# A change to a kernel

A Trainium2 kernel in raw Bass. Each change is traced through the code before it is run; then its result is given, and at the end why.

## The inputs

From the reference program:

~~~python
kernel_name = 'mk_xattn_ffn_d1_seqx_r2_b52df1'
~~~

The reference program's inputs, by name, type and shape:

~~~text
x: float32 [2, 1024, 2048]
pos_BxS: int32 [2, 1024]
ctx_1024: float32 [2, 2048, 512]
L0_xattn_attn_read_w: float32 [512, 3, 4]
L0_xattn_attn_read_g: float32 [1536]
L0_xattn_attn_read_b: float32 [1536]
L0_xattn_qkv_w: float32 [3, 512, 512]
L0_xattn_attn_wod_w: float32 [520, 512]
L0_xattn_attn_wab_w: float32 [112, 512]
L0_xattn_attn_wab_b: float32 [112]
L0_xattn_attn_du_w: float32 [512, 8]
L0_xattn_attn_du_b: float32 [512]
L0_xattn_mlp_read_w: float32 [512, 2, 4]
L0_xattn_mlp_read_g: float32 [1024]
L0_xattn_mlp_read_b: float32 [1024]
L0_xattn_mlp_wod_w: float32 [520, 2048]
L0_xattn_mlp_wab_w: float32 [112, 2048]
L0_xattn_mlp_wab_b: float32 [112]
L0_xattn_mlp_du_w: float32 [512, 8]
L0_xattn_mlp_du_b: float32 [512]
L0_ffn_A: float32 [8, 16, 2048]
L0_ffn_B: float32 [8, 2048, 16]
L0_ffn_Wr: float32 [8, 2048]
L0_ffn_br: float32 [8]
~~~

## The kernel

This version passes the check below. Parts that the changes do not touch are left out, as marked.

~~~python
from contextlib import ExitStack
import numpy as np
import concourse.bass as bass
from concourse import mybir
F32 = mybir.dt.float32
F32R = mybir.dt.float32r
BF16 = mybir.dt.bfloat16
I32 = mybir.dt.int32
ALU = mybir.AluOpType
ACT = mybir.ActivationFunctionType
AX_X = mybir.AxisListType.X
P = 128
B, L, D = 2, 1024, 2048
H, C = 512, 4
NH = 16
HD = H // NH
HALF = HD // 2
# ... lines 18 to 24 left out
T = B * L
NT = T // P
TPB = L // P
BLK = 512
TB = BLK // P
NBLK = T // BLK
# ... lines 31 to 34 left out
HCH = H // P
# ... lines 36 to 40 left out
RD1, RD2 = 3, 2
# ... lines 42 to 157 left out
    def wait_ge(self, sem, value):
        if value > self.met.get(sem.name, 0):
            self.met[sem.name] = value
            self.e.wait_ge(sem, value)
class Steps:
    def __init__(self, sem):
        self.sem, self.n = sem, 0
    def then_inc(self, instruction):
        self.n += 1
        instruction.then_inc(self.sem, 1)
        return self.n
class Ring:
    def __init__(self, banks, emptied, counts=None):
        self.banks, self.sems, self.turn, self.table = banks, emptied, 0, {}
# ... lines 172 to 180 left out
    def sem(self, key):
        return self.sems[self.table[key][0]]
    def before(self, key):
        return self.table[key][1]
    def emptied(self, key):
        return self.table[key][1] + self.table[key][2]
def program(nc, x, xT, pos, inv_freq, ident_in, causal_in, spread_in,
# ... lines 188 to 190 left out
    with ExitStack() as ctx:
        def sem(name):
            return ctx.enter_context(nc.semaphore(name))
        def sems(name, n):
            return [sem(f"{name}{k}") for k in range(n)]
        ps = ctx.enter_context(nc.psum_tensor("ps", [P, 8, 512], F32))
        def dram(name, shape, dt=F32):
            return nc.dram_tensor(name, shape, dt, kind="Internal").ap()
        rope_d = dram("rope_tables", [2, HALF, T])
        qk_d = dram("qk_split", [B, 2, NH, 2, 2, HALF, L])
# ... lines 201 to 205 left out
        v_d = dram("values", [B, P, TPB, H])
        base = (nc.sbuf_base + 31) // 32 * 32
        top = nc.sbuf_usable_end
        place = [base]
        def sb(name, shape, dt=F32):
            size = int(np.prod(shape[1:])) * (2 if dt == BF16 else 4)
            size = (size + 31) // 32 * 32
            assert place[0] + size <= top, (name, place[0] + size - top)
            t = nc.alloc_sbuf_tensor_at(name, shape, dt, offset=place[0])
            place[0] += size
            return t
        def move(dst, src):
            dst, src = (a.bitcast(F32) if a.dtype == F32R else a for a in (dst, src))
            return nc.sync.dma_start(dst, src)
        V, S, G = nc.vector, nc.scalar, nc.gpsimd
        pe, act, dve, pool, sp = (Engine(e) for e in (nc.tensor, nc.scalar, nc.vector, nc.gpsimd, nc.sync))
        dve_own, act_own, pool_own = (Steps(sem(n)) for n in ("dve_own", "act_own", "pool_own"))
        ident = sb("ident", [P, P])
        mhalf = sb("mhalf", [P, 4])
        rstd1 = sb("rstd1", [P, NT])
# ... lines 226 to 248 stand in the diff
        p_my = sb("p_ymoments", [P, 2, RD1, 2])
        p_sc = sb("p_yscale", [P, 2, 4, RD1])
# ... lines 251 to 268 stand in the diff
        rinv = sb("a_rowinv", [P, 4 * TB])
        rb = sb("a_rowinv_wide", [P, 4 * TB, HD])
        rT = sb("a_rowinv_T", [P, BLK])
        a_oT = [sb(f"a_oT{i}", [P, BLK]) for i in range(2)]
        a_pT = [sb(f"a_pT{i}", [P, 4 * TB * BLK]) for i in range(PTR)]
        w_raw = [sb(f"a_w_raw{i}", [P, HCH * P]) for i in range(2)]
        w_two = [sb(f"a_w_two{i}", [P, 2, HCH * P], F32R) for i in range(2)]
        attend_end = place[0]
        NW = 5
        win, w2, w2s = [], [], []
        for k in range(NW):
            start = place[0]
            win.append(sb(f"m_win{k}", [P, 2, HCH, P], F32R))
            end, place[0] = place[0], start
# ... lines 283 to 309 left out
        place[0] = start
# ... lines 311 to 313 left out
        place[0] = keep
# ... lines 315 to 341 left out
        hT_end, place[0] = place[0], hT_place
        hT_lo = sb("m_hT_lo", [P, MCH, BLK], F32R)
        place[0] = hT_end
        assert place[0] <= attend_end, place[0] - attend_end
        f_oT = [oTt[:, :, :]]
        for k, start, end in ((2, yhi_place, hT_place), (3, hT_place, attend_end)):
# ... lines 348 to 355 left out
            g1.append(sb(f"m_first_gate{k}", [P, 4, NA]))
            dlT.append(sb(f"m_first_lowT{k}", [P, P]))
            assert place[0] <= end
        place[0] = y2_place
        hs += [sb(f"m_last_hs{k}", [P, D]) for k in range(2)]
        assert place[0] <= y2_end
        place[0] = yhi_place
        m_x.append(sb("m_last_x", [P, D]))
        ident_loaded = sem("ident_loaded")
        memsets_done, tables_ready = sem("memsets_done"), sem("tables_ready")
        MHALF, ONES1, ZEROS = 1, 2, 2
        READ1, WSUM, WQ, MASKS, READ2, ASUM = 3, 4, 5, 7, 8, 9
        sums_mm = sem("sums_mm")
        emptied = sems("bank_emptied", 8)
# ... lines 370 to 376 stand in the diff
        var1_ready, rstd1_ready, read1_mm, z_ready = (
            sem(n) for n in ("var1_ready", "rstd1_ready", "read1_mm", "z_ready"))
        yvar1_ready, yrstd1_ready, yscale1_ready, y1_ready, turn1_mm = (
            sem(n) for n in ("yvar1_ready", "yrstd1_ready", "yscale1_ready", "y1_ready", "turn1_mm"))
        angles_ready, sines_ready, rope_stored = (
# ... lines 382 to 388 stand in the diff
        inv_ready, wide_ready, wide_turned, o_ready = (
            sem(n) for n in ("inv_ready", "wide_ready", "wide_turned", "o_ready"))
        oT_stored = sems("oT_stored", 2)
        raw_loaded, two_stored, two_ready = sems("raw_loaded", 4), sems("two_stored", 3), sem("two_ready")
        const2_loaded, rep2_loaded = (sem(n) for n in ("const2_loaded", "rep2_loaded"))
        oT_loaded, hs_loaded, mx_loaded = sems("oT_loaded", 4), sems("hs_loaded", 6), sems("mx_loaded", 2)
        hs_stored, out_stored = sems("hs_stored", 4), sems("out_stored", 6)
# ... lines 396 to 400 left out
        quarter_used = sems("quarter_used", 2)
# ... lines 402 to 405 left out
        wt_loaded = sems("wt_loaded", NW)
        mlp_mm, wod2_mm = sem("mlp_mm"), sem("wod2_mm")
        hhi_ready, hlo_ready = sem("hhi_ready"), sem("hlo_ready")
        eA_loaded, eB_loaded = sem("eA_loaded"), sem("eB_loaded")
        emean_ready = sem("emean_ready")
# ... lines 411 to 424 stand in the diff
            for n in range(3):
                pe.wait_ge(tables_ready, n + 1)
                nc.tensor.matmul(ps[:, 4 + n, :], ones1[:, :], flat[:, 512 * n:512 * n + 512],
                                 start=True, stop=True).then_inc(sums_mm, 1)
            zw = RD1 * HPC
            def read(i):
                b = read_bank(i)
                pe.wait_ge(xT_loaded[i % 2], 16 * (i // 2 + 1))
                if b:
                    pe.wait_ge(tables_ready, WSUM)
                pe.wait_ge(z_ready, i - 1 if i <= TB else i)
                for j in range(DCH):
# ... lines 437 to 445 stand in the diff
                    b, i = 4 + k % 4, blk * TB + q
# ... lines 447 to 498 stand in the diff
        def project_dve():
            n48 = DCH * RD1
            dve.wait_ge(rep1_loaded, 32)
            each = n48 // 3
            for n in range(3):
                V.tensor_tensor(read1[:, :, :, :].rearrange("p a b c -> p (a b) c")[:, each * n:each * n + each, :],
                                wrep1[:, each * n:each * n + each].unsqueeze(2).broadcast_to([P, each, HPC]),
                                p_spread[:, :].unsqueeze(1).broadcast_to([P, each, HPC]),
                                ALU.mult).then_inc(tables_ready, 1)
            zw = RD1 * HPC
            def read_a(i):
                s = i % 2
                dve.wait_ge(x_loaded[s], 16 * (i // 2 + 1))
# ... lines 512 to 519 left out
                dve_own.then_inc(V.tensor_scalar(negm1[:, i:i + 1], p_mv[:, s, 0:1], -1.0, None, ALU.mult))
                V.tensor_scalar(p_mv[:, s, 2:3], p_mv[:, s, 1:2], EPS, None, ALU.add).then_inc(var1_ready, 1)
            def centre(i):
# ... lines 523 to 525 left out
                dve.wait_ge(y1_ready, RD1 * (i - 1))
# ... lines 527 to 530 left out
                V.scalar_tensor_tensor(
# ... lines 532 to 534 left out
                    op0=ALU.mult, op1=ALU.add).then_inc(z_ready, 1)
            def moments(i):
# ... lines 537 to 545 left out
                n = dve_own.then_inc(V.tensor_tensor(p_mv[:, s, 3:4], rstd1[:, i:i + 1], rstd1[:, i:i + 1], ALU.mult))
                dve_own.then_inc(V.tensor_tensor(nmr1[:, i:i + 1], rstd1[:, i:i + 1], negm1[:, i:i + 1], ALU.mult))
                dve.wait_ge(dve_own.sem, n)
                V.tensor_scalar(p_sc[:, s, 0, :], p_my[:, s, :, 1], p_mv[:, s, 3:4], EPS,
                                ALU.mult, ALU.add).then_inc(yvar1_ready, 1)
            def scales(i):
                s = i % 2
                dve.wait_ge(yrstd1_ready, i + 1)
                n = dve_own.then_inc(V.tensor_scalar(p_sc[:, s, 2, :], p_sc[:, s, 1, :], rstd1[:, i:i + 1], None, ALU.mult))
                dve.wait_ge(dve_own.sem, n)
                V.scalar_tensor_tensor(out=p_sc[:, s, 3, :], in0=p_my[:, s, :, 0], scalar=-1.0, in1=p_sc[:, s, 2, :],
                                       op0=ALU.mult, op1=ALU.mult).then_inc(yscale1_ready, 1)
            def read_b(i):
                centre(i)
                moments(i)
# ... lines 561 to 579 stand in the diff
                dve_own.then_inc(V.tensor_tensor(rt[:, s, 1, :], ps[:, b2, :], sn_, ALU.mult))
                V.tensor_tensor(rt[:, s, 2, :], ps[:, b2, :], cs, ALU.mult).then_inc(emptied[b2], 1)
            def rotary_tables():
                TWO_PI = 2 * np.pi
                C1 = 6.28125
                C2 = float(np.float32(np.floor((TWO_PI - C1) * 2 ** 21) / 2 ** 21))
                C3 = float(np.float32(TWO_PI - C1 - C2))
# ... lines 587 to 589 left out
                n = dve_own.then_inc(V.tensor_copy(ang[:, :], posi[:, :]))
                dve.wait_ge(dve_own.sem, n)
                n = dve_own.then_inc(V.tensor_scalar(ang[:, :], ang[:, :], invf[:, 0:1], None, ALU.mult))
                dve.wait_ge(dve_own.sem, n)
                n = dve_own.then_inc(V.tensor_scalar(kk[:, :], ang[:, :], 1.0 / TWO_PI, MAGIC, ALU.mult, ALU.add))
                dve.wait_ge(dve_own.sem, n)
                n = dve_own.then_inc(V.tensor_scalar(kk[:, :], kk[:, :], MAGIC, None, ALU.subtract))
# ... lines 597 to 601 left out
                n = dve_own.then_inc(V.tensor_scalar(sn[:, 0, :], ang[:, :], float(np.pi / 2), None, ALU.add))
                dve.wait_ge(dve_own.sem, n)
                n = dve_own.then_inc(V.tensor_scalar(kk[:, :], sn[:, 0, :], PI, -TWO_PI, ALU.is_gt, ALU.mult))
                dve.wait_ge(dve_own.sem, n)
                n = dve_own.then_inc(V.tensor_tensor(sn[:, 0, :], sn[:, 0, :], kk[:, :], ALU.add))
                dve.wait_ge(dve_own.sem, n)
                dve_own.then_inc(V.tensor_scalar(sn[:, 0, :], sn[:, 0, :], PI, -PI, ALU.min, ALU.max))
                V.tensor_scalar(sn[:, 1, :], ang[:, :], PI, -PI, ALU.min, ALU.max).then_inc(angles_ready, 1)
            rotary_tables()
            dve.wait_ge(sums_mm, 3)
            V.tensor_copy(wsum[:, :], ps[:, 4:7, :].rearrange("p a b -> p (a b)")).then_inc(tables_ready, 1)
            read_a(0)
            dve.wait_ge(tables_ready, WSUM)
            for i in range(TB):
                centre(i)
                if i:
# ... lines 618 to 627 stand in the diff
                    V.tensor_copy(identb[:, :], ident[:, :]).then_inc(tables_ready, 1)
                    dve.wait_ge(causal_loaded, 16)
                    V.tensor_copy(causalb[:, :], cf[:, :]).then_inc(tables_ready, 1)
                for step in range(12):
                    if step < 8 and step % 2:
                        rope(blk, step // 2)
                    if blk + 1 < NBLK and step in READ_AT:
                        t, part = READ_AT[step]
                        (read_b if part else read_a)((blk + 1) * TB + t)
                if blk + 1 < NBLK:
                    turn(blk + 1)
        def project_act():
            nc.scalar.dma_start(invf[:, :], inv_freq).then_inc(rope_in_loaded, 16)
            nc.scalar.dma_start(posi[:, :], pos).then_inc(rope_in_loaded, 16)
# ... lines 642 to 648 stand in the diff
                act.wait_ge(rstd1_ready, i - 1)
                act.wait_ge(act_own.sem, act_own.n)
                S.activation(spare, p_x[s][:, :], ACT.Identity, accum_out=m[:, 0:1]).then_inc(total1_ready, 1)
            def squares(i):
                s, m = i % 2, p_mv[:, i % 2, :]
                act.wait_ge(negm1_ready, i)
                act_own.then_inc(S.activation(spare, p_x[s][:, :], ACT.Square, bias=negm1[:, i:i + 1],
                                              accum_out=m[:, 1:2]))
                act.wait_ge(act_own.sem, act_own.n)
                S.activation(m[:, 2:3], m[:, 1:2], ACT.Copy, scale=1.0 / D, bias=EPS).then_inc(x_summed[s], 1)
            def read_b(i):
                s = i % 2
                act.wait_ge(yscale1_ready, i + 1)
                if i >= YR:
                    act.wait_ge(turn1_mm, 12 * ((i - YR) // TB + 1))
                for o in range(RD1):
# ... lines 665 to 688 stand in the diff
            read_b(0)
            squares(2)
            total(3)
            read_b(1)
            squares(3)
# ... lines 694 to 702 stand in the diff
                        values(blk, step - 8)
# ... lines 704 to 710 stand in the diff
            pool.wait_ge(memsets_done, MHALF)
            def negated(i):
                pool.wait_ge(total1_ready, i)
                G.tensor_scalar(negm1[:, i:i + 1], p_mv[:, i % 2, 0:1], -1.0 / D, None, ALU.mult).then_inc(negm1_ready, 1)
            def read_a(i):
# ... lines 716 to 720 left out
                G.tensor_tensor(rstd1[:, i:i + 1], p_mv[:, s, 2:3], mhalf[:, 0:1], ALU.pow).then_inc(rstd1_ready, 1)
            def read_b(i):
# ... lines 723 to 730 stand in the diff
                G.tensor_tensor(rt[:, s, 0, :], rt[:, s, 0, :], rt[:, s, 1, :], ALU.subtract).then_inc(rotated, 1)
# ... lines 732 to 738 stand in the diff
            read_a(1)
            read_b(0)
            negated(2)
            read_b(1)
            read_a(2)
            negated(3)
# ... lines 745 to 757 stand in the diff
            def load(i):
                s = i % 2
                sp.wait_ge(read1_mm, i - 1)
                move(p_xT[s][:, :, :], xT[i]).then_inc(xT_loaded[s], 16)
                sp.wait_ge(x_summed[s], i // 2)
                move(p_x[s][:, :], x[i]).then_inc(x_loaded[s], 16)
# ... lines 764 to 766 left out
            move(gam1[:, :], gamma1_in).then_inc(scale1_loaded, 16)
            move(bet1[:, :], beta1_in).then_inc(scale1_loaded, 16)
            load(2)
            sp.wait_ge(sines_ready, 1)
# ... lines 771 to 815 stand in the diff
        NSETS = len(sets)
        units, unit_at = [], {}
        for si, (f4, q0, qn) in enumerate(sets):
            u = 0
            for qt in range(q0, q0 + qn):
                n_heads = 1 if qt >= 4 else 2 if qt >= 2 else 4
                for h0 in range(0, 4, n_heads):
                    unit_at[si, u] = len(units)
                    units.append((si, u, qt, tuple(range(h0, h0 + n_heads))))
# ... lines 825 to 827 left out
        n_units = [sum(1 for un in units if un[0] == si) for si in range(NSETS)] + [AFTER]
        last_unit_of_set = [max(n for n, un in enumerate(units) if un[0] == si) for si in range(NSETS)]
# ... lines 830 to 879 left out
        def attend_pe():
# ... lines 881 to 898 left out
            def turn(n):
                src = by_head(n, a_p[n % PR][:, :])
                pe.wait_ge(exp_ready, n + 1)
                for p, part in enumerate(parts_of(n)):
                    b = turned.bank((n, p))
                    pe.wait_ge(emptied[b], turned.before((n, p)))
                    for m_, (j, k) in enumerate(part):
                        m = nc.tensor.transpose(ps[:, b, P * m_:P * m_ + P], src[:, j, P * k:P * k + P], ident[:, :])
                    m.then_inc(turn_mm, 1)
# ... lines 908 to 941 left out
        def attend_dve():
# ... lines 943 to 947 left out
            def turn(n):
                si, u, qt, heads = units[n]
                kept, q = kept_of(si), qt - sets[si][1]
                for p, part in enumerate(parts_of(n)):
                    if by_act[n, p]:
                        continue
                    b = turned.bank((n, p))
                    (j0, k0), (j1, k1) = part[0], part[-1]
                    dve.wait_ge(turn_mm, n_turn_mm[n, p])
                    dve.wait_ge(values_mm, si - PTR + 1)
                    V.tensor_copy(kept[:, heads[j0]:heads[j1] + 1, k0:k1 + 1, P * q:P * q + P],
                                  ps[:, b, 0:P * len(part)].rearrange("p (a k b) -> p a k b", a=j1 + 1 - j0, b=P)
                                  ).then_inc(emptied[b], 1)
# ... lines 961 to 988 left out
        def attend_act():
# ... lines 990 to 1001 left out
            def turn(n):
                si, u, qt, heads = units[n]
                kept, q = kept_of(si), qt - sets[si][1]
                for p, part in enumerate(parts_of(n)):
                    if not by_act[n, p]:
                        continue
                    b = turned.bank((n, p))
                    (j0, k0), (j1, k1) = part[0], part[-1]
                    act.wait_ge(turn_mm, n_turn_mm[n, p])
                    act.wait_ge(values_mm, si - PTR + 1)
                    S.activation(kept[:, heads[j0]:heads[j1] + 1, k0:k1 + 1, P * q:P * q + P],
                                 ps[:, b, 0:P * len(part)].rearrange("p (a k b) -> p a k b", a=j1 + 1 - j0, b=P),
                                 ACT.Copy).then_inc(emptied[b], 1)
            def turn_sums(si):
# ... lines 1016 to 1018 left out
                S.activation(rT[:, 0:w], ps[:, b, 0:w], ACT.Copy).then_inc(emptied[b], 1)
# ... lines 1020 to 1035 left out
        def attend_pool():
            for n in range(NU):
                for u in pieces_at(n):
# ... lines 1039 to 1041 left out
                    m = pool_own.then_inc(G.tensor_scalar(w_two[s][:, 0, 0:w], w_raw[r][:, 0:w], 1.0, None, ALU.mult))
                    pool.wait_ge(pool_own.sem, m)
                    G.tensor_tensor(w_two[s][:, 1, 0:w], w_raw[r][:, 0:w], w_two[s][:, 0, 0:w].bitcast(F32),
                                    ALU.subtract).then_inc(two_ready, 1)
                if n == CONSTS_AT:
                    prepare_pool()
        def load_head(n):
            b, h = divmod(n, NH)
            s = n % NS
            src_q = qk_d[b, 0, h].rearrange("a c r t -> (a c r) t")
            src_k = qk_d[b, 1, h].rearrange("a c r t -> a (c r) t")
# ... lines 1053 to 1056 left out
            for r in range(4):
                move(ks[s][32 * r:32 * r + 32, :], src_k[r // 2]).then_inc(slot_loaded[s], 16)
        def load_v(f4):
            b, h4 = divmod(f4, NH // 4)
            s = f4 % VR
            if f4 >= VR:
                sp.wait_ge(values_mm, 3 * (f4 - VR) + 3)
# ... lines 1064 to 1081 stand in the diff
                    sp.wait_ge(two_ready, u - 3)
                    k, r = divmod(u - 2 * MCH, 2)
                    piece = mlp_inT[u] if u < 2 * MCH else wod2T[k][:, HALFW * r:HALFW * r + HALFW]
# ... lines 1085 to 1089 left out
            def store_o(si):
# ... lines 1091 to 1093 left out
                for q in range(qn):
                    move(oT_d[b * TPB + q0 + q, :, h4, :], a_oT[si % 2][:, P * q:P * q + P]).then_inc(oT_stored[si % 2], 16)
# ... lines 1096 to 1127 left out
        def prepare_sp():
# ... lines 1129 to 1132 left out
            for k, (wab, duw, dub) in enumerate(((wab1_b, du1T, du1_b), (wab2_b, du2T, du2_b))):
                sp.wait_ge(memsets_done, ZEROS + 4 * k + 1)
                move(duT[k][0:DR, :], duw).then_inc(const2_loaded, 16)
                move(duT[k][32:33, :], dub.unsqueeze(0)).then_inc(const2_loaded, 16)
                move(gates_b[k][:, DR:ABW], wab.unsqueeze(0).broadcast_to([P, GATES])).then_inc(const2_loaded, 16)
        def prepare_pool():
            for k in range(2):
                G.memset(duT[k][:, :], 0.0).then_inc(memsets_done, 1)
                G.memset(dlT[k][:, :], 0.0).then_inc(memsets_done, 1)
                pool.wait_ge(memsets_done, ZEROS + 4 * k + 2)
                G.memset(dlT[k][32:33, :], 1.0).then_inc(memsets_done, 1)
# ... lines 1144 to 1202 left out
        for what, i, part, q in order:
            first = what == "a" and i < TB
            pair = 2 if first and i % 2 else 4
# ... lines 1206 to 1240 left out
        for blk in range(NBLK):
# ... lines 1242 to 1306 left out
            pe.wait_ge(one.sem((what, i, "turn", q)), one.before((what, i, "turn", q)))
            for j in range(4):
                m = nc.tensor.transpose(bank_of(what, i, "turn", q)[:, P * j:P * j + P],
                                        h[:, P * (4 * q + j):P * (4 * q + j) + P], ident[:, :])
# ... lines 1311 to 1625 left out
            S.activation(tT[n % 2][:, :], bank_of(what, i, "turn", q), ACT.Copy).then_inc(one.sem((what, i, "turn", q)), 1)
        def write_act(what, i, part, q):
# ... lines 1628 to 1655 left out
            if part == "scale":
                if what == "a":
                    act.wait_ge(hs_loaded[h], hs_loads[what, i])
                    S.activation(hs[h][:, :], hs[h][:, :], ACT.Identity, bias=nmr1[:, i:i + 1],
                                 scale=rstd1[:, i:i + 1]).then_inc(hs_scaled, 1)
# ... lines 1661 to 1664 left out
            if part == "norm":
# ... lines 1666 to 1668 left out
                for a in range(2):
                    yv = bank_of(what, i, "read", a).rearrange("p (j o h) -> p j o h", o=RD2, h=HPC)
                    for o in range(RD2):
                        m = S.activation(y2[c][:, o, 256 * a:256 * a + 256].rearrange("p (j h) -> p j h", h=HPC),
                                         yv[:, :, o, :], ACT.Identity, bias=m_sc[:, c, 2, o:o + 1],
                                         scale=m_sc[:, c, 1, o:o + 1])
# ... lines 1675 to 1679 left out
        def expert_act(i, part, q):
            X, m, spare = hs[hs_of["w", i]], e_mv[i % 4], m_x[x_place(i)]
# ... lines 1682 to 1876 left out
def kernel(x, pos_BxS, ctx_1024, L0_xattn_attn_read_w, L0_xattn_attn_read_g, L0_xattn_attn_read_b,
# ... lines 1878 to 1926 left out
    for name, a in arrays.items():
        named[f"in_{name}"] = a
        args.append(nc.dram_tensor(f"in_{name}", a.shape, mybir.dt.from_np(a.dtype), kind="ExternalInput").ap())
# ... lines 1930 to 1933 left out
~~~

## The check

Each version is built for the chip and then run in the instruction-level simulator with its race detector on. The run must end, and the outputs must be finite and agree with the reference within bounds. A version can fail by a data race, a semaphore race, a deadlock, NaN or inf, wrong values, a read of memory that it has not written, or a refusal by the build. The simulator fills memory that was never written with NaN and refuses most reads of bytes that still belong to an earlier tile.

## Change 1, to the kernel above

~~~diff
--- before.py
+++ after.py
@@ -226,23 +226,37 @@
         nmr1 = sb("nmr1", [P, NT])
         keep = place[0]
         negm1 = sb("p_negmean", [P, NT])
-        XR, YR = 2, 6
+        XR, YR, RR = 2, 5, 3
         p_x = [sb(f"p_x{i}", [P, D]) for i in range(XR)]
         p_xT = [sb(f"p_xT{i}", [P, DCH, P]) for i in range(XR)]
         p_z = [sb(f"p_z{i}", [P, DCH, RD1, HPC]) for i in range(2)]
         p_y = [sb(f"p_y{i}", [P, RD1, H]) for i in range(YR)]
         reads_end = place[0]
-        wq = sb("p_wqkv", [P, 3 * HCH, H])
+        whi = sb("p_wqkv_hi", [P, 3 * HCH, H], F32R)
+        wraw_place = place[0]
+        wraw = sb("p_wqkv", [P, 3 * HCH, H])
+        place[0] = wraw_place
+        wlo = sb("p_wqkv_lo", [P, 3 * HCH, H], F32R)
         read1 = sb("p_read1", [P, DCH, RD1, HPC])
         wsum = sb("p_read1_sum", [P, DCH * RD1 * HPC])
         gam1 = sb("p_gamma1", [P, RD1 * HCH])
         bet1 = sb("p_beta1", [P, RD1 * HCH])
-        tab = [sb(f"p_cos_sin{i}", [P, 2, BLK]) for i in range(2)]
-        yT = sb("p_yT", [P, RD1 * HCH, BLK])
-        rt = sb("p_rope", [P, 2, 4, BLK])
-        hi = sb("p_rope_hi", [P, 2, 2, BLK], F32R)
-        lo = sb("p_rope_lo", [P, 2, 2, BLK], F32R)
-        p_v = [sb(f"p_v{i}", [P, TB, H]) for i in range(2)]
+        tab = sb("p_cos_sin", [P, 2, BLK])
+        yh = [sb(f"p_yT_hi{i}", [P, HCH, BLK], F32R) for i in range(2)]
+        yT_place = place[0]
+        yT = [sb(f"p_yT{i}", [P, HCH, BLK]) for i in range(2)]
+        place[0] = yT_place
+        yl = [sb(f"p_yT_lo{i}", [P, HCH, BLK], F32R) for i in range(2)]
+        rt_place = place[0]
+        rt = sb("p_rope", [P, RR, 4, BLK])
+        rt_end, place[0] = place[0], rt_place
+        posi = sb("p_pos_i", [P, T // 8], I32)
+        ang = sb("p_angle", [P, T // 8])
+        kk = sb("p_turns", [P, T // 8])
+        sn = sb("p_sine", [P, 2, T // 8])
+        assert place[0] <= rt_end
+        place[0] = rt_end
+        p_v = sb("p_v", [P, TB, H])
         p_st = sb("p_stats", [P, 2, 4, 6])
         p_mv = sb("p_moments", [P, 2, 8])
         p_sy = sb("p_ystats", [P, 2, RD1, 6])
@@ -251,18 +265,15 @@
         p_spread = sb("p_spread", [P, HPC])
         wrep1 = sb("p_read1_rep", [P, DCH * RD1])
         ones1 = sb("p_ones", [P, P])
-        posi = sb("p_pos_i", [P, T // 8], I32)
         invf = sb("p_inv_freq", [P, 1])
         cf = sb("p_causal_f32", [P, P])
-        ang = sb("p_angle", [P, T // 8])
-        kk = sb("p_turns", [P, T // 8])
-        sn = sb("p_sine", [P, 2, T // 8])
         place[0] = keep
         NS, VR, PR, PTR = 8, 3, 3, 2
         qs = [sb(f"a_q{i}", [P, L], F32R) for i in range(NS)]
         ks = [sb(f"a_k{i}", [P, L], F32R) for i in range(NS)]
-        a_v = [sb(f"a_v{i}", [P, TPB, P]) for i in range(VR)]
+        a_v = [sb(f"a_v{i}", [P, TPB, P]) for i in range(VR - 1)]
         assert place[0] <= reads_end
+        a_v.append(sb(f"a_v{VR - 1}", [P, TPB, P]))
         a_p = [sb(f"a_p{i}", [P, L]) for i in range(PR)]
         negmax = sb("a_negmax", [P, 4, 4])
         rsum = sb("a_rowsum", [P, 2, 4 * TB])
@@ -370,7 +381,7 @@
         rep1_loaded, rope_in_loaded, causal_loaded, scale1_loaded, wq_loaded, wkv_loaded = (
             sem(n) for n in ("rep1_loaded", "rope_in_loaded", "causal_loaded", "scale1_loaded", "wq_loaded",
                              "wkv_loaded"))
-        x_loaded, xT_loaded, tab_loaded = sems("x_loaded", 2), sems("xT_loaded", 2), sems("tab_loaded", 2)
+        x_loaded, xT_loaded, tab_loaded = sems("x_loaded", 2), sems("xT_loaded", 2), sem("tab_loaded")
         x_summed = sems("x_summed", 2)
         total1_ready, square1_ready, negm1_ready = (
             sem(n) for n in ("total1_ready", "square1_ready", "negm1_ready"))
@@ -382,7 +393,9 @@
             sem(n) for n in ("angles_ready", "sines_ready", "rope_stored"))
         qk_mm, v_mm, rotated, hi_ready, lo_ready = (
             sem(n) for n in ("qk_mm", "v_mm", "rotated", "hi_ready", "lo_ready"))
-        split_stored, v_stored = sems("split_stored", 2), sems("v_stored", 2)
+        split_stored, v_stored = sems("split_stored", RR), sem("v_stored")
+        whi_ready, wklo_ready, wvlo_ready = sem("whi_ready"), sem("wklo_ready"), sem("wvlo_ready")
+        y1hi_ready, y1lo_dve, y1lo_pool = sem("y1hi_ready"), sem("y1lo_dve"), sem("y1lo_pool")
         slot_loaded, v_loaded = sems("slot_loaded", NS), sems("v_loaded", 3)
         scores_mm, max_ready, exp_ready, turn_mm, values_mm = (
             sem(n) for n in ("scores_mm", "max_ready", "exp_ready", "turn_mm", "values_mm"))
@@ -411,14 +424,26 @@
         evar_ready, erstd_ready, emax_ready, eexp_ready, elw_ready, elwT_mm, eout_mm = (
             sem(n) for n in ("evar_ready", "erstd_ready", "emax_ready", "eexp_ready", "elw_ready", "elwT_mm", "eout_mm"))
         def turn1_before(blk, k):
-            return 6 * blk + k // 4
+            return 6 * blk + (0, 1, 3)[k // HCH]
         def qk_before(blk, n):
-            return 6 * blk + 3 + n // 4
+            return 6 * blk + (2, 4)[n // 4]
         def v_before(blk):
             return 6 * blk + 5
+        RAW_BY_DVE, LO_BY_DVE = (0, 1, 4, 5), (0, 1)
+        def halves_of(blk, k):
+            s = (3 * blk + k // HCH) % 2
+            return yh[s][:, k % HCH, :], yl[s][:, k % HCH, :], yT[s][:, k % HCH, :]
+        def halves_are_free(e, blk, w):
+            if w == 1:
+                e.wait_ge(v_mm, 4 * blk)
+            else:
+                e.wait_ge(qk_mm, 8 * blk + 2 * w)
+        def rope_stored_before(u, s):
+            return 64 * sum(1 for v in range(u) if v % RR == s)
         def read_bank(i):
             return 4 if i in (1, 3) else 0
         READ_AT = {3 * t: (t, 0) for t in range(TB)} | {3 * t + 1: (t, 1) for t in range(TB)}
+        QSCALE = float(1.0 / np.float32(np.sqrt(HD)))
         def project_pe():
             pe.wait_ge(memsets_done, ONES1)
             flat = read1[:, :, :, :].rearrange("p a b c -> p (a b c)")
@@ -437,9 +462,9 @@
                     m = nc.tensor.matmul(ps[:, b + j // 4, zw * (j % 4):zw * (j % 4) + zw], p_xT[i % 2][:, j, :],
                                          read1[:, j, :, :].rearrange("p a b -> p (a b)"), start=True, stop=True)
                 m.then_inc(read1_mm, 1)
-            def turn(blk):
+            def turn(blk, w):
                 pe.wait_ge(ident_loaded, 16)
-                if blk == 0:
+                if blk == 0 and w == 0:
                     pe.wait_ge(z_ready, TB)
                 def one_of(k, q):
                     o, hc = divmod(k, HCH)
@@ -447,52 +472,80 @@
                     pe.wait_ge(y1_ready, RD1 * i + o + 1)
                     return nc.tensor.transpose(ps[:, b, P * q:P * q + P],
                                                p_y[i % YR][:, o, P * hc:P * hc + P], ident[:, :])
-                if blk == 0:
+                if blk == 0 and w == 0:
                     for q in range(TB):
-                        for k in range(4):
+                        for k in range(HCH):
                             m = one_of(k, q)
                             if q == TB - 1:
                                 m.then_inc(turn1_mm, 1)
-                for k in range(0 if blk else 4, RD1 * HCH):
+                    return
+                for k in range(HCH * w, HCH * w + HCH):
                     pe.wait_ge(emptied[4 + k % 4], turn1_before(blk, k))
+                    if k - HCH in RAW_BY_DVE:
+                        pe.wait_ge(y1hi_ready, 12 * blk + k - HCH + 1)
                     for q in range(TB):
                         m = one_of(k, q)
                     m.then_inc(turn1_mm, 1)
+            def upper_is_there(blk, k):
+                pe.wait_ge(y1hi_ready, 12 * blk + k + 1)
+            def lower_is_there(blk, k):
+                if k in LO_BY_DVE:
+                    pe.wait_ge(y1lo_dve, len(LO_BY_DVE) * blk + k + 1)
+                else:
+                    pe.wait_ge(y1lo_pool, (12 - len(LO_BY_DVE)) * blk + k - len(LO_BY_DVE) + 1)
             def qkv(blk):
                 for n in range(8):
                     w, oc, half = n // 4, n // 2 % 2, n % 2
                     b = 4 + n % 4
-                    pe.wait_ge(tables_ready, WQ)
+                    if n == 4:
+                        turn(blk, 2)
                     pe.wait_ge(emptied[b], qk_before(blk, n))
+                    if n < 4 and n + HCH in RAW_BY_DVE:
+                        upper_is_there(blk, n + HCH)
                     col = (half * 2 + oc) * P
+                    pe.wait_ge(whi_ready, HCH * w + HCH)
                     if w:
-                        pe.wait_ge(wkv_loaded, 16)
+                        pe.wait_ge(wklo_ready, HCH)
+                    else:
+                        pe.wait_ge(tables_ready, WQ)
                     for ic in range(HCH):
                         k = w * HCH + ic
-                        pe.wait_ge(emptied[4 + k % 4], turn1_before(blk, k) + 1)
-                        m = nc.tensor.matmul(ps[:, b, :], wq[:, k, col:col + P], yT[:, k, :],
-                                             start=(ic == 0), stop=(ic == HCH - 1))
+                        upper_is_there(blk, k)
+                        for j, ww in enumerate((whi, wlo)):
+                            nc.tensor.matmul(ps[:, b, :], ww[:, k, col:col + P], halves_of(blk, k)[0],
+                                             start=(ic == 0 and j == 0), stop=False)
+                    for ic in range(HCH):
+                        k = w * HCH + ic
+                        lower_is_there(blk, k)
+                        m = nc.tensor.matmul(ps[:, b, :], whi[:, k, col:col + P], halves_of(blk, k)[1],
+                                             start=False, stop=(ic == HCH - 1))
                     m.then_inc(qk_mm, 1)
                     yield
                 for q in range(TB):
-                    pe.wait_ge(wkv_loaded, 16)
+                    pe.wait_ge(whi_ready, 3 * HCH)
+                    pe.wait_ge(wvlo_ready, HCH)
                     pe.wait_ge(emptied[4 + q], v_before(blk))
                     for ic in range(HCH):
                         k = 2 * HCH + ic
-                        pe.wait_ge(emptied[4 + k % 4], turn1_before(blk, k) + 1)
-                        m = nc.tensor.matmul(ps[:, 4 + q, :], yT[:, k, P * q:P * q + P], wq[:, k, :],
-                                             start=(ic == 0), stop=(ic == HCH - 1))
+                        upper_is_there(blk, k)
+                        lower_is_there(blk, k)
+                        yhi_, ylo_ = (t[:, P * q:P * q + P] for t in halves_of(blk, k)[0:2])
+                        for j, (y_, ww) in enumerate(((yhi_, whi), (yhi_, wlo), (ylo_, whi))):
+                            m = nc.tensor.matmul(ps[:, 4 + q, :], y_, ww[:, k, :],
+                                                 start=(ic == 0 and j == 0), stop=(ic == HCH - 1 and j == 2))
                     m.then_inc(v_mm, 1)
                     yield
             for i in range(TB + 1):
                 read(i)
-            turn(0)
+            for w in range(2):
+                turn(0, w)
             for blk in range(NBLK):
                 for step, _ in enumerate(qkv(blk)):
                     if blk + 1 < NBLK and step in READ_AT and READ_AT[step][1] == 0 and (blk, step) != (0, 0):
                         read((blk + 1) * TB + READ_AT[step][0])
                 if blk + 1 < NBLK:
-                    turn(blk + 1)
+                    for w in range(2):
+                        turn(blk + 1, w)
         BY_ACT = (1, 2, 3)
         def by_dve(i):
             return sum(1 for j in range(i + 1) if j not in BY_ACT)
@@ -561,19 +614,32 @@
                 scales(i)
             def turn(blk):
                 dve.wait_ge(scale1_loaded, 32)
-                for k in range(1, RD1 * HCH, 2):
+                def raw(k):
                     b = 4 + k % 4
                     dve.wait_ge(turn1_mm, 12 * blk + k + 1)
-                    dve.wait_ge(v_mm, 4 * blk)
-                    V.tensor_scalar(yT[:, k, :], ps[:, b, :], gam1[:, k:k + 1], bet1[:, k:k + 1],
+                    halves_are_free(dve, blk, k // HCH)
+                    V.tensor_scalar(halves_of(blk, k)[2], ps[:, b, :], gam1[:, k:k + 1], bet1[:, k:k + 1],
                                     ALU.mult, ALU.add).then_inc(emptied[b], 1)
+                def lower(k):
+                    b = 4 + k % 4
+                    yhi_, ylo_, whole = halves_of(blk, k)
+                    dve.wait_ge(emptied[b], turn1_before(blk, k) + 1)
+                    dve.wait_ge(y1hi_ready, 12 * blk + k + 1)
+                    V.tensor_tensor(ylo_, whole, yhi_.bitcast(F32), ALU.subtract).then_inc(y1lo_dve, 1)
+                raw(0)
+                raw(1)
+                lower(0)
+                lower(1)
+                raw(4)
+                raw(5)
             def rope(blk, pair):
-                s, u = pair % 2, 4 * blk + pair
+                u = 4 * blk + pair
+                s = u % RR
                 b1, b2 = 4 + 2 * pair % 4, 5 + 2 * pair % 4
-                cs, sn_ = tab[blk % 2][:, 0, :], tab[blk % 2][:, 1, :]
+                cs, sn_ = tab[:, 0, :], tab[:, 1, :]
                 dve.wait_ge(qk_mm, 8 * blk + 2 * pair + 1)
-                dve.wait_ge(tab_loaded[blk % 2], 32 * (blk // 2 + 1))
-                dve.wait_ge(lo_ready, 2 * u - 2)
+                dve.wait_ge(tab_loaded, 32 * (blk + 1))
+                dve.wait_ge(split_stored[s], rope_stored_before(u, s))
                 dve_own.then_inc(V.tensor_tensor(rt[:, s, 0, :], ps[:, b1, :], cs, ALU.mult))
                 V.tensor_tensor(rt[:, s, 3, :], ps[:, b1, :], sn_, ALU.mult).then_inc(emptied[b1], 1)
                 dve.wait_ge(qk_mm, 8 * blk + 2 * pair + 2)
@@ -618,10 +684,16 @@
                     scales(i - 1)
                 moments(i)
             scales(TB - 1)
-            dve.wait_ge(wq_loaded, 16)
-            V.tensor_scalar(wq[:, 0:HCH, :], wq[:, 0:HCH, :], float(1.0 / np.float32(np.sqrt(HD))), None,
-                            ALU.mult).then_inc(tables_ready, 1)
+            for k in range(HCH):
+                dve.wait_ge(whi_ready, k + 1)
+                m = V.scalar_tensor_tensor(out=wlo[:, k, :], in0=wraw[:, k, :], scalar=QSCALE,
+                                           in1=whi[:, k, :].bitcast(F32), op0=ALU.mult, op1=ALU.subtract)
+            m.then_inc(tables_ready, 1)
             turn(0)
+            for k in range(HCH, 2 * HCH):
+                dve.wait_ge(whi_ready, k + 1)
+                V.tensor_tensor(wlo[:, k, :], wraw[:, k, :], whi[:, k, :].bitcast(F32),
+                                ALU.subtract).then_inc(wklo_ready, 1)
             for blk in range(NBLK):
                 if blk == NBLK - 1:
                     dve.wait_ge(ident_loaded, 16)
@@ -642,7 +714,7 @@
             act.wait_ge(angles_ready, 1)
             S.activation(sn[:, :, :], sn[:, :, :], ACT.Sin).then_inc(sines_ready, 1)
             S.preload_act_table_set(ACT_SET)
-            spare = p_v[0][:, :, :].rearrange("p a b -> p (a b)")
+            spare = p_v[:, :, :].rearrange("p a b -> p (a b)")
             def total(i):
                 s, m = i % 2, p_mv[:, i % 2, :]
                 act.wait_ge(x_loaded[s], 16 * (i // 2 + 1))
@@ -665,24 +737,34 @@
                     m = S.activation(p_y[i % YR][:, o, :].rearrange("p (a b) -> p a b", b=HPC), p_z[s][:, :, o, :],
                                      ACT.Identity, bias=p_sc[:, s, 3, o:o + 1], scale=p_sc[:, s, 2, o:o + 1])
                     m.then_inc(y1_ready, 1)
-            def turn(blk):
+            def weights_upper(w):
+                for k in range(HCH * w, HCH * w + HCH):
+                    act.wait_ge(wkv_loaded if w else wq_loaded, 16)
+                    S.activation(whi[:, k, :], wraw[:, k, :], ACT.Copy,
+                                 scale=1.0 if w else QSCALE).then_inc(whi_ready, 1)
+            def turn(blk, w):
                 act.wait_ge(scale1_loaded, 32)
-                for k in range(0, RD1 * HCH, 2):
+                for k in range(HCH * w, HCH * w + HCH):
                     b = 4 + k % 4
+                    yhi_, ylo_, whole = halves_of(blk, k)
                     act.wait_ge(turn1_mm, 12 * blk + k + 1)
-                    act.wait_ge(v_mm, 4 * blk)
-                    S.activation(yT[:, k, :], ps[:, b, :], ACT.Identity, bias=bet1[:, k:k + 1],
-                                 scale=gam1[:, k:k + 1]).then_inc(emptied[b], 1)
+                    halves_are_free(act, blk, w)
+                    S.activation(yhi_, ps[:, b, :], ACT.Identity, bias=bet1[:, k:k + 1],
+                                 scale=gam1[:, k:k + 1]).then_inc(y1hi_ready, 1)
+                    if k not in RAW_BY_DVE:
+                        S.activation(whole, ps[:, b, :], ACT.Identity, bias=bet1[:, k:k + 1],
+                                     scale=gam1[:, k:k + 1]).then_inc(emptied[b], 1)
             def round_rope(blk, pair):
-                s, u = pair % 2, 4 * blk + pair
-                act.wait_ge(split_stored[s], 64 * (2 * blk + pair // 2))
+                u = 4 * blk + pair
+                s = u % RR
                 for h in range(2):
                     act.wait_ge(rotated, 2 * u + h + 1)
-                    S.activation(hi[:, s, h, :], rt[:, s, 2 * h, :], ACT.Copy).then_inc(hi_ready, 1)
+                    S.activation(rt[:, s, 2 * h + 1, :].bitcast(F32R), rt[:, s, 2 * h, :],
+                                 ACT.Copy).then_inc(hi_ready, 1)
             def values(blk, q):
                 act.wait_ge(v_mm, 4 * blk + q + 1)
-                act.wait_ge(v_stored[blk % 2], 16 * (blk // 2))
-                S.activation(p_v[blk % 2][:, q, :], ps[:, 4 + q, :], ACT.Copy).then_inc(emptied[4 + q], 1)
+                act.wait_ge(v_stored, 16 * blk)
+                S.activation(p_v[:, q, :], ps[:, 4 + q, :], ACT.Copy).then_inc(emptied[4 + q], 1)
             total(1)
             squares(1)
             total(2)
@@ -694,9 +776,16 @@
             read_b(2)
             read_b(3)
             act.wait_ge(act_own.sem, act_own.n)
-            turn(0)
+            weights_upper(0)
+            for w in range(2):
+                turn(0, w)
+            weights_upper(1)
             for blk in range(NBLK):
                 for step in range(12):
+                    if step == 3:
+                        turn(blk, 2)
+                        if blk == 0:
+                            weights_upper(2)
                     if step < 8 and step % 2:
                         round_rope(blk, step // 2)
                     if step >= 8:
@@ -704,7 +793,8 @@
                     if blk + 1 < NBLK and step in READ_AT and READ_AT[step][1]:
                         read_b((blk + 1) * TB + READ_AT[step][0])
                 if blk + 1 < NBLK:
-                    turn(blk + 1)
+                    for w in range(2):
+                        turn(blk + 1, w)
         def project_pool():
             G.memset(mhalf[:, :], -0.5).then_inc(memsets_done, 1)
             G.memset(ones1[:, :], 1.0).then_inc(memsets_done, 1)
@@ -723,8 +813,15 @@
                 s = i % 2
                 pool.wait_ge(yvar1_ready, i + 1)
                 G.tensor_tensor(p_sc[:, s, 1, :], p_sc[:, s, 0, :], mhalf[:, 0:RD1], ALU.pow).then_inc(yrstd1_ready, 1)
+            def lower(blk, ks):
+                for k in ks:
+                    yhi_, ylo_, whole = halves_of(blk, k)
+                    pool.wait_ge(emptied[4 + k % 4], turn1_before(blk, k) + 1)
+                    pool.wait_ge(y1hi_ready, 12 * blk + k + 1)
+                    G.tensor_tensor(ylo_, whole, yhi_.bitcast(F32), ALU.subtract).then_inc(y1lo_pool, 1)
             def rope(blk, pair):
-                s, u = pair % 2, 4 * blk + pair
+                u = 4 * blk + pair
+                s = u % RR
                 b1, b2 = 4 + 2 * pair % 4, 5 + 2 * pair % 4
                 pool.wait_ge(emptied[b1], qk_before(blk, 2 * pair) + 1)
                 pool.wait_ge(emptied[b2], qk_before(blk, 2 * pair + 1) + 1)
@@ -732,7 +829,7 @@
                 G.tensor_tensor(rt[:, s, 2, :], rt[:, s, 2, :], rt[:, s, 3, :], ALU.add).then_inc(rotated, 1)
                 for h in range(2):
                     pool.wait_ge(hi_ready, 2 * u + h + 1)
-                    G.tensor_tensor(lo[:, s, h, :], rt[:, s, 2 * h, :], hi[:, s, h, :].bitcast(F32),
+                    G.tensor_tensor(rt[:, s, 2 * h, :].bitcast(F32R), rt[:, s, 2 * h, :], rt[:, s, 2 * h + 1, :],
                                     ALU.subtract).then_inc(lo_ready, 1)
             read_a(0)
             negated(1)
@@ -745,13 +842,23 @@
             read_a(3)
             read_b(2)
             read_b(3)
+            lower(0, range(2, 2 * HCH))
             for blk in range(NBLK):
                 for step in range(12):
                     if step < 8 and step % 2:
                         rope(blk, step // 2)
+                    if step == 3:
+                        lower(blk, range(2 * HCH, 3 * HCH))
+                        if blk == 0:
+                            for k in range(2 * HCH, 3 * HCH):
+                                pool.wait_ge(whi_ready, k + 1)
+                                G.tensor_tensor(wlo[:, k, :], wraw[:, k, :], whi[:, k, :].bitcast(F32),
+                                                ALU.subtract).then_inc(wvlo_ready, 1)
                     if blk + 1 < NBLK and step in READ_AT:
                         t, part = READ_AT[step]
                         (read_b if part else read_a)((blk + 1) * TB + t)
+                if blk + 1 < NBLK:
+                    lower(blk + 1, range(2, 2 * HCH))
         def project_sp():
             move(p_spread[:, :], spread_in).then_inc(rep1_loaded, 16)
             move(wrep1[:, :], read1_in).then_inc(rep1_loaded, 16)
@@ -771,45 +878,46 @@
             for w in range(2):
                 move(rope_d[w].rearrange("f (k t) -> k f t", k=8), sn[:, w, :]).then_inc(rope_stored, 16)
             load(3)
-            move(wq[:, 0:HCH, :], qkvT[:, 0:HCH, :]).then_inc(wq_loaded, 16)
+            move(wraw[:, 0:HCH, :], qkvT[:, 0:HCH, :]).then_inc(wq_loaded, 16)
             load(TB)
-            move(wq[:, HCH:3 * HCH, :], qkvT[:, HCH:3 * HCH, :]).then_inc(wkv_loaded, 16)
+            move(wraw[:, HCH:3 * HCH, :], qkvT[:, HCH:3 * HCH, :]).then_inc(wkv_loaded, 16)
             sp.wait_ge(rope_stored, 32)
             def load_tab(blk):
-                s = blk % 2
-                if blk >= 2:
-                    sp.wait_ge(emptied[7], qk_before(blk - 2, 7) + 1)
+                if blk:
+                    sp.wait_ge(emptied[7], qk_before(blk - 1, 7) + 1)
                 for w in range(2):
-                    move(tab[s][:, w, :], rope_d[w, :, blk * BLK:(blk + 1) * BLK].unsqueeze(0).broadcast_to(
-                        [P // HALF, HALF, BLK])).then_inc(tab_loaded[s], 16)
+                    move(tab[:, w, :], rope_d[w, :, blk * BLK:(blk + 1) * BLK].unsqueeze(0).broadcast_to(
+                        [P // HALF, HALF, BLK])).then_inc(tab_loaded, 16)
             def store_qk(blk, pair):
                 w, oc = divmod(pair, 2)
-                s, u = pair % 2, 4 * blk + pair
+                u = 4 * blk + pair
+                s = u % RR
                 b, t0 = divmod(blk * BLK, L)
                 for h in range(2):
                     sp.wait_ge(hi_ready, 2 * u + h + 1)
-                    move(qk_d[b, w, 8 * oc:8 * oc + 8, 0, h, :, t0:t0 + BLK], hi[:, s, h, :]).then_inc(split_stored[s], 16)
+                    move(qk_d[b, w, 8 * oc:8 * oc + 8, 0, h, :, t0:t0 + BLK],
+                         rt[:, s, 2 * h + 1, :]).then_inc(split_stored[s], 16)
                     sp.wait_ge(lo_ready, 2 * u + h + 1)
-                    move(qk_d[b, w, 8 * oc:8 * oc + 8, 1, h, :, t0:t0 + BLK], lo[:, s, h, :]).then_inc(split_stored[s], 16)
+                    move(qk_d[b, w, 8 * oc:8 * oc + 8, 1, h, :, t0:t0 + BLK],
+                         rt[:, s, 2 * h, :]).then_inc(split_stored[s], 16)
             load_tab(0)
             load(TB + 1)
             move(cf[:, :], causal_in).then_inc(causal_loaded, 16)
-            load_tab(1)
             for blk in range(NBLK):
                 for step in range(12):
                     if step < 8 and step % 2:
                         store_qk(blk, step // 2)
+                    if blk == NBLK - 1 and step == 3:
+                        load_first_heads()
                     if blk + 1 < NBLK and step in READ_AT and READ_AT[step][1]:
                         i = (blk + 1) * TB + READ_AT[step][0] + 2
                         if i < NT:
                             load(i)
                 b, t0 = divmod(blk * BLK, L)
+                if blk + 1 < NBLK:
+                    load_tab(blk + 1)
                 sp.wait_ge(emptied[7], v_before(blk) + 1)
-                move(v_d[b, :, t0 // P:t0 // P + TB, :], p_v[blk % 2][:, :, :]).then_inc(v_stored[blk % 2], 16)
-                if blk + 2 < NBLK:
-                    load_tab(blk + 2)
-                if blk == NBLK - 2:
-                    load_first_heads()
+                move(v_d[b, :, t0 // P:t0 // P + TB, :], p_v[:, :, :]).then_inc(v_stored, 16)
         PROJECT_EMPTIED = 6 * NBLK
         fours = B * NH // 4
         sets = [(f4, q0, qn) for f4 in range(fours) for q0, qn in ((0, 4), (4, 2), (6, 2))]
@@ -1064,18 +1172,18 @@
             move(a_v[s][:, :, :], v_d[b, :, :, P * h4:P * h4 + P]).then_inc(v_loaded[s], 16)
         def load_first_heads():
             sp.wait_ge(turn1_mm, 12 * NBLK)
-            for s in range(2):
-                sp.wait_ge(split_stored[s], 64 * 2 * (L // BLK))
-                sp.wait_ge(v_stored[s], 16)
+            for s in range(RR):
+                sp.wait_ge(split_stored[s], rope_stored_before(4 * (L // BLK), s))
+            sp.wait_ge(v_stored, 16 * (L // BLK))
             load_head(0)
             load_head(1)
             load_v(0)
             load_head(2)
             load_head(3)
         def attend_sp():
-            for s in range(2):
-                sp.wait_ge(split_stored[s], 64 * 2 * NBLK)
-                sp.wait_ge(v_stored[s], 16 * (NBLK // 2))
+            for s in range(RR):
+                sp.wait_ge(split_stored[s], rope_stored_before(4 * NBLK, s))
+            sp.wait_ge(v_stored, 16 * NBLK)
             sp.wait_ge(v_mm, 4 * NBLK)
             def load_raw(u):
                 if u < PIECES:
~~~

### Trace

1. Hunks in order.
- SBUF: `YR` 5, `RR` 3; `whi`; `wraw`/`wlo` aliased; one `tab`; `yh[2]`; `yT`/`yl` aliased; `posi`..`sn` under `rt`; one `p_v`.
- `a_v[2]` moves past the `reads_end` assert.
- Semaphores: single `tab_loaded`, `v_stored`; three `split_stored`; six new ones.
- New `turn1_before`, `qk_before`, `halves_of`, `halves_are_free`, `rope_stored_before`, `QSCALE`.
- PE: `turn(blk, w)`, three-product F32R `qkv`, banks 4–7.
- DVE: `raw`, `lower`, `rope` slot `u % 3`, `wlo` for q and k.
- ACT: `spare`, `weights_upper`, `turn`, `round_rope` into `rt`, `values`, new order.
- Pool: `lower`, in-place low half, `wlo` for v.
- SP: `wraw` loads, `load_tab`, `store_qk`, `load_first_heads` at block 3 step 3, final waits.

2. Space. `DCH` and `HPC` are defined in omitted lines; `n48` gives DCH = 16 and `flat` (1536) gives HPC = 32. In KiB: `p_x` 16, `p_xT` 16, `p_z` 12, `p_y` 30, weights 48, `read1`+`wsum` 12, `tab` 4, `yh`+`yT` 32, `rt` 24, `p_v` 8 = 202 KiB = 206,848 B. The prefix is 512+32+64+64 = 672. The small tiles, padded, are 64+64+64+192+64+160+64+96+128+192+512+32+512 = 2,144. Total 209,664 B against about 208 KiB (the Trainium skill, "SBUF — State Buffer"): about 3,200 B to spare. `qs`, `ks` and two `a_v` take 72 KiB, under `reads_end` at 74 KiB + 64 B. `posi`..`sn` take 5 of 24 KiB.

3. `emptied[4..7]` per block and bank: turn w0, turn w1, qk n<4, turn w2, qk n≥4, v. The prior counts are 0, 1, 2, 3, 4, 5, matching `(0, 1, 3)`, `(2, 4)` and 5. Each k increments once: DVE `raw` for 0, 1, 4, 5, ACT's `whole` otherwise. Six per block agrees with `PROJECT_EMPTIED`.

4. Ready counts. ACT gives `y1hi_ready` in the order k = 0..7, then 8..11, so `12 * blk + k + 1` names k. Pool lowers 2..7, then 8..11: ten per block; k=2, block 0 waits 1, and k=11, block 3 waits 40. DVE lowers 0 and 1: two per block. `tables_ready` still gets its fifth increment from the last `wlo` write, so WQ = 5 holds.

5. Half slots `s = (3*blk + w) % 2`: block 0 uses 0, 1, 0; block 1 uses 1, 0, 1; block 3 uses 1, 0, 1. Is a slot rewritten while PE reads it? w0 follows the previous block's k and waits `qk_mm` `8*blk`; w1 follows the previous v and waits `v_mm` `4*blk`; w2 follows this block's q and waits `8*blk + 4`. PE passed `lower_is_there` before those increments, so the in-place subtractions are finished too. Closed by `halves_are_free`.

6. Readers of a turned bank. For k = 0, block 0, bank 4:
- ACT: `act.wait_ge(turn1_mm, 1)`, then `S.activation(yhi_, ps[:, b, :], ...).then_inc(y1hi_ready, 1)`.
- DVE `raw(0)`: `dve.wait_ge(turn1_mm, 1)`, `halves_are_free` (`qk_mm` 0), then `V.tensor_scalar(halves_of(blk, k)[2], ps[:, b, :], ...)`.

Does anything order the two? DVE's earlier waits reach `whi_ready` 4, which ACT gives before its `turn`. DVE first waits on `y1hi_ready` in `lower(0)`, after `raw(0)` and `raw(1)`. ACT never waits on `emptied[4]` in `turn`. For `raw(4)`, DVE has seen `y1hi_ready` 2 only, while ACT's read for k=4 is increment 5. Banks 4 and 5 are each read on all 128 partitions by both engines with no order, twice a block; in blocks 1 to 3 both are released by the same `turn1_mm` value. The Trainium skill, "PSUM — Partial Sum Buffer", states that two engines on one bank and quadrant at once raise a collision, ScalarE read against VectorE read included, and that the readers mostly get wrong data. The old code split k by parity, one reader per bank. This is an unordered PSUM bank conflict.

7. PE overwriting those banks. Turn k=4, 5 waits `emptied` 1 (DVE) and `y1hi_ready` k−3 (ACT). qk n=0, 1 waits `emptied` 2 and `upper_is_there(blk, n + HCH)`. For the other k, `emptied` comes from ACT's second read. Write-after-read is covered, so these waits guard PE only and leave step 6 open.

8. Aliases. `wraw` is written by DMA, read by ACT after `wq_loaded`/`wkv_loaded`, and overwritten as `wlo` after `whi_ready` k+1. PE reads `wlo` after WQ, `wklo_ready` 4, `wvlo_ready` 4. `yl` is written under its own name before `lower_is_there`. `rt` slot 0 covers `sn`: DVE waits `tab_loaded` 32, and SP issues those loads after `rope_stored` 32.

9. Rope ring. u = 0, 1, 2 wait 0; u=3 waits `split_stored[0]` 64; u=15 waits 320. The removed `lo_ready` wait and ACT's `split_stored` wait are replaced by this one, since all four stores of the slot must land. ACT writes part 1 after `rotated` 2u+1 and part 3 after 2u+2, the increments of the Pool ops that read them. The final waits are 384, 320, 320.

10. Single semaphores. `load_tab(1)` waits `emptied[7]` 5, DVE's last rope op of block 0, itself behind `tab_loaded` 32. `values(2, q)` waits `v_stored` 32 and store 2 is issued only after `emptied[7]` 18, so the wait for 32 in `load_first_heads` cannot be filled by store 2.

11. `YR` = 5. i=5 (step 4) rewrites `p_y[0]` and waits `turn1_mm` 12, reached by `turn(0, 2)` at n=4. i=8 waits 12 for tile 3; i=9 waits 24; i=15 waits 36 for tile 10. `load_first_heads` waits 48 before it covers `p_x`, `p_z`, `p_y[0]` and `p_y[3]`. The call of `load_v(2)`, whose tile overlaps `whi`, is in omitted lines; `attend_sp` opens with `v_mm` 16.

12. Cycles. PE `turn(blk, 2)` needs DVE ropes 0 and 1, which need stores of the previous block's pairs 1 and 2. ACT's `round_rope(blk, 1)` and Pool's `rope(blk, 1)` come after that turn and do not feed it. DVE's k-weight loop needs `whi_ready` 8, given after `turn(0, 1)`, which needs `raw(0)` and `raw(1)`, issued earlier. No cycle appears on these paths.

13. Operands and values. Both matmul operands are F32R, N = 512, one group per bank with `start` on its first matmul. Pool touches SBUF only. On F32R outputs from `scalar_tensor_tensor` the Trainium skill does not say. Only the low×low product is dropped, and `QSCALE` is applied to both q halves.

14. Weighing. Counts, slots, aliases and space close on printed lines. The fault of step 6 is a missing order on every schedule, first met at k=0 of block 0 on bank 4. The remaining doubt is whether the detector reports two reads. The expected first failure is a PSUM bank conflict between ACT's `yhi_` read and DVE's `raw`.

Verdict before the run: it fails with a data race (chance of passing: 24 in 100).

### Result

The version failed with a data race.

~~~text
PsumBankConflict: PSUM bank conflict (core 0): DVE READ(ps) and the earlier Activation READ(ps) both use PSUM bank 4, partitions 0-31, and nothing orders them: the earlier instruction is Activation instruction #29 and engine DVE is only synchronized with Activation instructions through #28.
Prior Instruction I-9892 : ACT Activation wait:S[turn1_mm]>=1 out=[dt.float32r@p_yT_hi0_73_set:[[2048, 128], [1, 512]]] in=[dt.float32@ps_set+2048:[[4096, 128], [1, 512]], dt.float32@p_beta1_71_set:[[12, 128], [1, 1]], dt.float32@p_gamma1_70_set:[[12, 128], [1, 1]], 0] func=ActivationFunctionType.Identity  update:S[y1hi_ready]++1
Current Instruction I-12852 : DVE TensorScalarPtr wait:S[turn1_mm]>=1 out=[dt.float32@p_yT0_75_set:[[2048, 128], [1, 512]]] in=[dt.float32@ps_set+2048:[[4096, 128], [1, 512]], dt.float32@p_gamma1_70_set:[[12, 128], [1, 1]], dt.float32@p_beta1_71_set:[[12, 128], [1, 1]]] op0=AluOpType.mult reverse0=False op1=AluOpType.add reverse1=False apply_transpose=False is_tensor_scalar_addr=False is_scalar_tensor_tensor=False is_tensor_tensor_scan=False negate_second_output=False  update:S[bank_emptied4]++1
~~~

## Trying a fix

Step 6 found this fault: Activation #29 is the `yhi_` read of bank 4 for k=0, and DVE, synchronized only through #28, is in `raw(0)`. `raw` must wait for that read's `y1hi_ready` count, which covers k=0, 1, 4 and 5 in every block.

~~~diff
--- before.py
+++ after.py
@@ -618,4 +618,5 @@
                     b = 4 + k % 4
                     dve.wait_ge(turn1_mm, 12 * blk + k + 1)
+                    dve.wait_ge(y1hi_ready, 12 * blk + k + 1)
                     halves_are_free(dve, blk, k // HCH)
                     V.tensor_scalar(halves_of(blk, k)[2], ps[:, b, :], gam1[:, k:k + 1], bet1[:, k:k + 1],
~~~

ACT alone raises `y1hi_ready`, in order of k, so the count `12 * blk + k + 1` puts its bank read before DVE's. PE still waits for `emptied` before reuse. The new waits close no cycle: ACT reaches k=4 and 5 after `raw(0)` and `raw(1)`, which need only its first two increments. No count or space total changes. A second fault hidden behind this one, likely in left-out attention lines, remains the main risk. Chance of passing: 80 in 100.

The patched version passed the check.

The pass confirms that DVE's bank read now follows ACT's and that the check meets no second fault; the patched version was not run on a chip. The patch cures the fault. Only the simultaneous reading of one bank is given up, and all of the change stays. The reverse order would also serve: ACT could wait for `raw`'s `emptied` count before its `yhi_` read at those k.

## Why change 1 failed

The rule is from the Trainium skill, "PSUM — Partial Sum Buffer": two engines may not use one bank and quadrant at once, two reads included. Before the change the parity split of k gave each bank one reader in the turn.

By that page a chip is harmed whenever the reads overlap: it raises a collision error and the readers mostly get wrong data.

The trace in hindsight. Step 6 decided it and holds. The result settles the doubt of step 14: the detector reports two reads. The pass of the patched version shows that the space of step 2 and the F32R outputs left open in step 13 are accepted, and that the check meets no cycle of the kind sought in step 12. Step 2 inferred `DCH` and `HPC` from omitted definitions, with a nominal limit; step 12's search passed over omitted lines; step 11 leaned on `attend_sp` for the unseen `load_v(2)` call. Step 14 was therefore wrong that space and aliases close on printed lines. Step 12 was also wrong to put all of Pool's `rope(blk, 1)` after the turn: its two rotations wait only for DVE's `emptied` counts, and only its subtractions wait for the `hi_ready` that ACT gives after its own `turn(blk, 2)`. With the patch, the `y1hi_ready` guards of step 7 on PE are covered by DVE's `emptied` increment, which now comes after ACT's read.

To carry over. When a change lets two engines use the same PSUM bank and quadrant, check that a wait, direct or through other engines, puts one access after the completion of the other. A shared wait on the matmul semaphore orders ScalarE's and VectorE's reads of that result after TensorE, not against each other, and two reads of one bank and quadrant collide when they overlap.
